# A change to a kernel

A Trainium2 kernel in raw Bass. Each change is traced through the code before it is run; then its result is given, and at the end why.

## The inputs

The reference program's inputs, by name, type and shape:

~~~text
L0_attn_x: float32 [2, 1024, 512]
L0_attn_Wq: float32 [512, 512]
L0_attn_bq: float32 [512]
L0_attn_Bq: float32 [16, 512]
L0_attn_Aq: float32 [512, 16]
L0_attn_Wk: float32 [512, 512]
L0_attn_bk: float32 [512]
L0_attn_Bk: float32 [16, 512]
L0_attn_Ak: float32 [512, 16]
L0_attn_Wv: float32 [512, 512]
L0_attn_bv: float32 [512]
L0_attn_Bv: float32 [16, 512]
L0_attn_Av: float32 [512, 16]
L0_attn_Wo: float32 [512, 512]
L0_attn_bo: float32 [512]
L0_attn_Bo: float32 [16, 512]
L0_attn_Ao: float32 [512, 16]
L0_ffn_Wg: float32 [512, 8]
L0_ffn_W1: float32 [8, 512, 704]
L0_ffn_W3: float32 [8, 512, 704]
L0_ffn_W2: float32 [8, 704, 512]
L0_ffn_sw1: float32 [512, 704]
L0_ffn_sw3: float32 [512, 704]
L0_ffn_sw2: float32 [704, 512]
~~~

## The kernel

This version passes the check below. Parts that the changes do not touch are left out, as marked.

~~~python
from contextlib import ExitStack
import concourse.bass as bass
from concourse import mybir
F32 = mybir.dt.float32
FR = mybir.dt.float32r
BF16 = mybir.dt.bfloat16
U32 = mybir.dt.uint32
ACT = mybir.ActivationFunctionType
ALU = mybir.AluOpType
AX = mybir.AxisListType
P = 128
B, L, D = 2, 1024, 512
T = B * L
NT = T // P
DC = D // P
HEADS = 16
HD = D // HEADS
HG = P // HD
NG = HEADS // HG
RANK = 16
LORA = 8.0 / RANK
SCALE = float(HD) ** -0.5
HALF = 512
KC = L // P
E = 8
CAP = T // E
F = 704
FC = 6
FTAIL = F - 5 * P
EPS = 1e-5
W_ORDER = (2, 0, 1, 3)
SPLIT = ((0, 0), (0, 1), (1, 0))
class Arena:
    def __init__(self, nc, start, end):
        self.nc, self.at, self.end = nc, start, end
    def __call__(self, name, shape, dt):
        size = mybir.dt.size(dt)
        for n in shape[1:]:
            size *= n
        t = self.nc.alloc_sbuf_tensor_at(name, shape, dt, offset=self.at)
        self.at += (size + 31) // 32 * 32
        assert self.at <= self.end, (name, self.at, self.end)
        return t
class Chain:
    def __init__(self, eng, sem, base=0):
        self.eng, self.sem, self.base, self.k = eng, sem, base, 0
    def __call__(self, ins):
        ins.then_inc(self.sem, 1)
        self.k += 1
        self.eng.wait_ge(self.sem, self.base + self.k)
SUMS_AT = 2
SUMS = 7
ADDS = 2 * (SUMS - 1)
RING = 4
WORK, SCORE = 3, 2
def smax_uses(ahead, start=0, stop=HG * HALF // P * 2):
    return [("smax", ahead, hh, qt, n) for hh in range(HG) for qt in range(HALF // P) for n in range(2)][start:stop]
EARLY = (16, 12)
LAST_SMAX = smax_uses(1)[-1]
PRO_USES = smax_uses(1) + [("mrow",)] + smax_uses(2, 0, EARLY[0])
PRO_PLACE = [10, 18, 26]
PRO_PROJ = [(1, 0), (1, 1), (0, 0), (0, 1), (1, 0), (1, 1), (0, 0)]
def half_uses(slot, last):
    odd = slot % 2
    plan = [[] for _ in range(KC)]
    if not (last and slot == 3):
        uses = smax_uses(1, EARLY[odd])
        for kc, n in enumerate((3, 3, 5, 5, 4) if odd else (5, 5, 3, 3)):
            plan[kc] += [uses.pop(0) for _ in range(n)]
        plan[5 if odd else 4].append(("mrow",))
    if not (last and slot >= 2):
        uses = smax_uses(2, 0, EARLY[1 - odd])
        for kc, n in zip(range(KC - 4, KC), (1, 5, 5, 5) if odd else (3, 3, 3, 3)):
            plan[kc] += [uses.pop(0) for _ in range(n)]
    return plan
def half_proj(slot):
    return {2: (1, 0), 4: (1, 1), 6: (0, 0)} if slot % 2 else {0: (0, 1)}
class Half:
    def __init__(self, g, h, last=False):
        self.g, self.h, self.slot, self.last = g, h, h % 4, last
        self.b, self.hf = self.slot // 2, h % 2
        self.first = isinstance(g, int) and g == 0 and h == 0
        self.plan, self.proj = half_uses(self.slot, last), {} if last else half_proj(self.slot)
        self.uses = [u for kc in self.plan for u in kc]
        self.start = len(PRO_USES) + sum(n_uses(i, last) for i in range(h))
        before = len(PRO_USES) if self.first else n_uses(h + 3, last and h > 0)
        self.before = before
    def halves(self, per, plus=0):
        return self.g * (4 * per) + (self.h * per + plus)
    def units(self, per, plus=0):
        return self.g * (2 * per) + (self.h // 2 * per + plus)
    def number(self, j):
        return self.g * GROUP_USES + (self.start + j)
    def bank_before(self, j):
        if j >= WORK:
            return j - WORK
        return max(k for k in range(self.before) if k % WORK == j) - self.before
    def projected(self, plus=0):
        return self.units(4, len(PRO_PROJ) + self.h % 2 + plus)
    def piece(self, kc, hh):
        places = ((kc // 2 * 2, 2), (kc // 2 * 2, 3), (kc // 2 * 2 + 1, 1), (kc // 2 * 2 + 1, 2))
        if (kc, hh) in places and kc // 2 * 2 in self.proj:
            return self.proj[kc // 2 * 2], places.index((kc, hh))
        return None, 0
    def after(self, kc, hh):
        n = len(self.plan[kc])
        return self.plan[kc][(n * hh + HG - 1) // HG:(n * (hh + 1) + HG - 1) // HG]
    def find(self, use):
        return self.uses.index(use)
def n_uses(h, last):
    return sum(len(kc) for kc in half_uses(h % 4, last))
GROUP_USES = sum(n_uses(i, False) for i in range(4))
def all_halves(eng, half, end):
    half(Half(0, 0))
    with eng.Fori(0, NG - 1) as g:
        for h in range(1, 5):
            half(Half(g, h))
    for h in range(1, 4):
        half(Half(NG - 1, h, True))
    end(Half(NG - 1, 4, True))
CONV_BEFORE = {1: ((13, 0),), 2: ((13, 1), (2, 0)), 3: ((13, 2), (2, 1)), 4: ((13, 3), (2, 2)), 5: ((13, 4), (2, 3))}
CONV_OWN = {0: ((13, 5), (2, 4)), 1: ((2, 5),)}
def tail(c):
    return 0 if c < FC - 1 else P - FTAIL
def emit(nc, ctx, x, W, bias, bo, Bm, Am, Wg, W1, W3, W2, sw1, sw3, sw2, out):
    sems = {}
    def sem(name):
        if name not in sems:
            sems[name] = ctx.enter_context(nc.semaphore(name))
        return sems[name]
    bank = [ctx.enter_context(nc.psum_tensor(f"bank{i}", [P, 512], F32))[:] for i in range(8)]
    work, score_bank = bank[0:WORK], bank[WORK:WORK + SCORE]
    pj, ov, dn = bank[5:8]
    wt_d = nc.dram_tensor("wt_d", [4, 2, P, DC, D], F32).ap()
    v_d = nc.dram_tensor("v_d", [T, D], F32).ap()
    attn_d = nc.dram_tensor("attn_d", [D, T], F32).ap()
    xd_d = nc.dram_tensor("xd_d", [E * CAP, D], F32).ap()
    oe_d = nc.dram_tensor("oe_d", [E * CAP, D], F32).ap()
    x_rows = x.rearrange("b l d -> (b l) d")
    out_rows = out.rearrange("b l d -> (b l) d")
    v_rows = v_d.rearrange("(t p) d -> p t d", p=P)
    attn_cols = attn_d.rearrange("(c p) t -> p c t", p=P)
    keep = Arena(nc, (nc.sbuf_base + 31) // 32 * 32, nc.sbuf_usable_end)
    xT = [keep(f"xT{s}", [P, DC, T], FR) for s in ("hi", "lo")]
    ident = keep("ident", [P, P], F32)
    ones32 = keep("ones32", [P, HD], F32)
    wg_raw = keep("wg_raw", [P, DC, E], F32)
    region = keep.at
    att = Arena(nc, region, nc.sbuf_usable_end)
    Qs = [att("Qs0", [P, HG, L], FR)]
    Ks = [att("Ks0", [P, HG, L], FR)]
    plane = [[att(f"plane_{m}{s}", [P, L], FR) for s in ("hi", "lo")] for m in "qk"]
    V = [att(f"V{i}", [P, KC, P], F32) for i in range(2)]
    Wsl = att("Wsl", [P, 2, 2, DC, P], FR)
    bcol = att("bcol", [P, 2], F32)
    mx = [att(f"mx{i}", [P, 16, 2], F32) for i in range(2)]
    nm = att("nm", [P, 16], F32)
    mrow = att("mrow", [16, P], FR)
    rden = att("rden", [P, HALF], F32)
    attn_sb = [att(f"attn_sb{i}", [P, HALF], F32) for i in range(2)]
    overlay = att.at
    Qs.append(att("Qs1", [P, HG, L], FR))
    Ks.append(att("Ks1", [P, HG, L], FR))
    prob = [att(f"prob{i}", [P, HG, HALF], F32) for i in range(RING)]
    psum = att("psum", [P, HG, HALF], F32)
    stp = Arena(nc, overlay, att.at)
    w_raw = [stp(f"w_raw{i}", [P, DC, D], F32) for i in range(2)]
    xin = [stp(f"xin{i}", [P, D], F32) for i in range(4)]
    w_stage = [[stp(f"w_stage{i}{s}", [P, D], FR) for s in ("hi", "lo")] for i in range(2)]
    wv = [stp(f"wv{s}", [P, DC, D], FR) for s in ("hi", "lo")]
    bv_bc = stp("bv_bc", [P, D], F32)
    v_sb = [stp(f"v_sb{i}", [P, D], F32) for i in range(2)]
    lora_a = stp("lora_a", [P, 4, DC, RANK], F32)
    lora_b = stp("lora_b", [P, D], F32)
    lora_at = stp("lora_at", [P, D], F32)
    ffn = Arena(nc, region, nc.sbuf_usable_end)
    rows = ffn("rows", [P, NT, D], F32)
# ... lines 178 to 212 left out
    def f32(ap):
        return ap.bitcast(F32)
    def w_bank(k):
        return bank[(4 if k < 3 * DC else WORK) + k % 2]
    def cols(i, j):
        return bass.ds(i * 512 + j * P, P)
    def up_cols(wd, c):
        return wd.rearrange("(c p) h -> p c h", p=P)[:, :, c * P:min((c + 1) * P, F)]
    @block.sync
    def _(sp):
        def value(e):
            return e if isinstance(e, int) else sp.snap(e)
        for m in range(4):
            sp.dma_start(lora_b[32 * m:32 * m + RANK, :], Bm[m]).then_inc(sem("lora_ld"), 16)
            sp.dma_start(lora_a[:, m], Am[m].rearrange("(c p) r -> p c r", p=P)).then_inc(sem("lora_ld"), 16)
        def load_w(n):
            if n >= 2:
                sp.wait_ge(sem("w_mm"), DC * (n - 1))
            sp.dma_start(w_raw[n % 2][:], W[W_ORDER[n]].rearrange("(c p) d -> p c d", p=P)).then_inc(sem(f"w_ld{n % 2}"), 16)
        def load_x(i):
            for j in range(4):
                if i:
                    sp.wait_ge(sem("x_t"), 4 * i + j - 3)
                sp.dma_start(xin[j][:], x_rows[(4 * i + j) * P:(4 * i + j + 1) * P, :]).then_inc(sem(f"x_ld{j}"), 16)
# ... lines 237 to 246 left out
        def load_slot(c):
            for m in (1, 0):
                for s in range(2):
                    sp.dma_start(f32(Wsl[:, m, s]), wt_d[m, s][:, :, bass.ds(c, P)]).then_inc(sem("qk"[m] + "_ld"), 16)
                sp.dma_start(bcol[:, m:m + 1],
                             bias[m][bass.ds(c, P)].rearrange("(p o) -> p o", o=1)).then_inc(sem("qk"[m] + "_ld"), 16)
        def load_v(b, c):
            sp.dma_start(V[b][:], v_rows[:, b * KC:(b + 1) * KC, bass.ds(c, P)]).then_inc(sem(f"v_ld{b}"), 16)
        def stack(b, m, pair):
            dst, parts = ((Qs[b], (0, 1, 0)), (Ks[b], (0, 0, 1)))[m]
            for hh in (2 * pair, 2 * pair + 1):
                for r, s in enumerate(parts):
                    sp.dma_start(f32(dst[32 * r:32 * r + 32, hh, :]),
                                 f32(plane[m][s][32 * hh:32 * hh + 32, :])).then_inc(sem(f"{'qk'[m]}_stack_{pair}"), 16)
        def put_mrow(b, hf, need):
            sp.wait_ge(sem("wk_done"), need)
            for hh in range(HG):
                sp.dma_start(f32(Qs[b][96:97, hh, hf * HALF:(hf + 1) * HALF]),
                             f32(mrow[4 * hh:4 * hh + 4, :])).then_inc(sem("mrow_ld"), 16)
        def next_mrow(v):
            if ("mrow",) in v.uses:
                put_mrow((v.slot + 1) % 4 // 2, 1 - v.hf, value(v.number(v.find(("mrow",)) + 1)))
        def stack_unit(b, k_need, q_need, v=None):
            sp.wait_ge(sem("pj_done"), k_need)
            stack(b, 1, 0)
            sp.wait_ge(sem("pj_done"), q_need)
            stack(b, 0, 0)
            if v is not None:
                next_mrow(v)
            stack(b, 1, 1)
            stack(b, 0, 1)
# ... lines 278 to 289 left out
        def half(v):
            if v.proj and v.slot % 2 == 0:
                stack_unit(1 - v.b, value(v.projected()), value(v.projected(1)), v)
                c, used = value(v.g * P + (v.h // 4 * P + v.b * P)), value(v.halves(KC))
                if not v.first:
                    sp.wait_ge(sem("pv_done"), used)
                load_v(1 - v.b, c)
            elif v.proj and v.slot == 1:
                c, need = value((v.g + 1) * P), value(v.projected())
                sp.wait_ge(sem("pj_done"), need)
                load_slot(c)
            if not v.proj or v.slot % 2:
                next_mrow(v)
            if not v.first:
                store(v)
        def store(v):
            b, hf = (v.slot + 3) % 4 // 2, 1 - v.hf
            r, need = value(v.g * P), value(v.halves(1, 1))
            sp.wait_ge(sem("at_done"), need)
            sp.dma_start(attn_d[bass.ds(r, P), b * L + hf * HALF:b * L + (hf + 1) * HALF],
                         attn_sb[hf][:]).then_inc(sem(f"at_st{hf}"), 16)
# ... lines 311 to 326 left out
        def load13(wa, wb, c):
            if c < FC - 1:
                da, db = raw13[c % 2][:, 0], raw13[c % 2][:, 1]
            else:
                da, db = raw13[c % 2][:, 0, :, 0:FTAIL], raw13[c % 2][:, 0, :, FTAIL:P]
            sp.dma_start(da, up_cols(wa, c)).then_inc(sem(f"raw13_ld{c % 2}"), 16)
            sp.dma_start(db, up_cols(wb, c)).then_inc(sem(f"raw13_ld{c % 2}"), 16)
        def load2(wc, c):
            sp.dma_start(raw2[c % 2][tail(c):P, :], wc[c * P:min((c + 1) * P, F), :]).then_inc(sem(f"raw2_ld{c % 2}"), 16)
        def load_set(wa, wb, wc, done, chunks):
            for kind, c in chunks:
                name = "conv13" if kind == 13 else "conv2"
                if not (isinstance(done, int) and done + c < 2):
                    need = value(done + (c - 1))
                    sp.wait_ge(sem(name), need)
                if kind == 13:
                    load13(wa, wb, c)
                else:
                    load2(wc, c)
# ... lines 346 to 366 left out
    def _(po):
# ... lines 368 to 372 left out
        def store_w(n):
            m = W_ORDER[n]
            for dc in range(DC):
                k = (n - 1) * DC + dc
                po.wait_ge(sem("w_lo"), k + DC + 1)
                for s in range(2):
                    po.dma_start(wt_d[m, s][:, dc, :], f32(w_stage[k % 2][s][:])).then_inc(sem(f"w_st{k % 2}_{s}"), 16)
        def store_v(i):
            for t in range(4 * i, 4 * i + 4):
                po.wait_ge(sem("v_done"), t + 1)
                po.dma_start(v_d[t * P:(t + 1) * P, :], v_sb[t % 2][:]).then_inc(sem(f"v_st{t % 2}"), 16)
# ... lines 384 to 394 left out
        for i in range(2):
            po.memset(f32(Ks[i][96:97, :, :]), 1.0).then_inc(sem("ks_ones"), 1)
        def sums(v, first):
            if not first:
                po.wait_ge(sem("den_done"), v)
            for kc in range(1, SUMS):
                for p in range(2):
                    pr = slice(2 * p, 2 * p + 2)
                    po.wait_ge(sem("exp_done"), v * (HG * KC) + (HG * kc + 2 * p + 2))
                    if kc > 1:
                        po.wait_ge(sem("sum_done"), v * ADDS + (2 * (kc - 2) + p + 1))
                    po.tensor_tensor(psum[:, pr], (prob[0] if kc == 1 else psum)[:, pr], prob[kc % RING][:, pr],
                                     ALU.add).then_inc(sem("sum_done"), 1)
        sums(0, True)
        with po.Fori(1, 4 * NG) as v:
            sums(v, False)
        po.wait_ge(sem("at_st0"), 16 * (2 * NG + 1))
        po.wait_ge(sem("at_st1"), 16 * (2 * NG + 1))
# ... lines 413 to 420 left out
        po.iota(r3["io"][:], pattern=[[0, NT], [1, E]], base=-E, channel_multiplier=0,
                allow_small_or_imprecise_dtypes=True).then_inc(sem("iota"), 1)
        po.wait_ge(sem("bo_ld"), 16)
        with po.Fori(0, 4) as i:
# ... lines 425 to 430 left out
        for t in range(NT):
            po.indirect_dma_start(out=xd_d, out_offset=bass.IndirectOffsetOnAxis(ap=sidx[:, t:t + 1], axis=0),
                                  in_=rows[:, t, :], in_offset=None, bounds_check=E * CAP - 1,
                                  oob_is_err=False).then_inc(sem("scat"), 16)
        with po.Fori(0, E) as e:
            for i in range(2):
# ... lines 437 to 440 left out
        for t in range(NT):
            if t >= 8:
                po.wait_ge(sem("z_done"), t - 7)
            po.indirect_dma_start(out=got[t % 8][:], out_offset=None, in_=oe_d,
                                  in_offset=bass.IndirectOffsetOnAxis(ap=gidx[:, t:t + 1], axis=0),
                                  bounds_check=E * CAP - 1, oob_is_err=False).then_inc(sem(f"gath{t % 8}"), 16)
    @block.tensor
    def _(pe):
        def split3(dst, lhs, rhs):
            for dc in range(DC):
                for k, (a, b) in enumerate(SPLIT):
                    mm = nc.tensor.matmul(dst, lhs(a, dc), rhs(b, dc), start=dc == 0 and k == 0,
                                          stop=dc == DC - 1 and k == 2)
            return mm
        def turn(dst, src):
            for c in range(DC):
                mm = nc.tensor.transpose(dst[:, c * P:(c + 1) * P], src[:, c * P:(c + 1) * P], ident[:])
            return mm
        pe.sem_inc(sem("o_full"), 2)
        pe.sem_inc(sem("used2"), 2)
        pe.sem_inc(sem("xd_t"), 2)
        pe.wait_ge(sem("const"), 2)
        pe.wait_ge(sem("lora_ld"), 16 * 8)
        for n, m in enumerate(W_ORDER):
            for oc in range(DC):
                mm = nc.tensor.transpose(bank[n][0:RANK, oc * P:(oc + 1) * P], lora_a[:, m, oc, :], ident[:])
            mm.then_inc(sem("a_t"), 1)
        def weights(n, start=0, stop=DC):
            m = W_ORDER[n]
            pe.wait_ge(sem("a_ev"), n + 1)
            pe.wait_ge(sem(f"w_ld{n % 2}"), 16 * (n // 2 + 1))
            for dc in range(start, stop):
                k = n * DC + dc
                dst = w_bank(k)
                if k >= 2:
                    pe.wait_ge(sem("w_lo"), k - 1)
                nc.tensor.matmul(dst, lora_b[32 * m:32 * m + RANK, dc * P:(dc + 1) * P],
                                 lora_at[32 * m:32 * m + RANK, :], start=True, stop=False)
                for oc in range(DC):
                    mm = nc.tensor.matmul(dst[:, oc * P:(oc + 1) * P], w_raw[n % 2][:, oc, dc * P:(dc + 1) * P],
                                          ident[:], start=False, stop=oc == DC - 1)
                mm.then_inc(sem("w_mm"), 1)
        def turn_x(i):
            for j in range(4):
                pe.wait_ge(sem(f"x_ld{j}"), i * 16 + 16)
                if i:
                    pe.wait_ge(sem("x_lo"), i * 4 + (j - 3))
                turn(bank[j], xin[j]).then_inc(sem("x_t"), 1)
        def make_v(i):
            pe.wait_ge(sem("w_lo"), DC)
            for t in range(4 * i, 4 * i + 4):
                pe.wait_ge(sem("x_lo"), t + 1)
                if t >= 2:
                    pe.wait_ge(sem("v_done"), t - 1)
                split3(bank[6 + t % 2], lambda a, dc: xT[a][:, dc, t * P:(t + 1) * P],
                       lambda p, dc: wv[p][:, dc, :]).then_inc(sem("v_mm"), 1)
        weights(0)
        pe.wait_ge(sem("a_ev"), 4)
        turn_x(0)
        weights(1)
        make_v(0)
        turn_x(1)
        weights(2)
        make_v(1)
        for i in (2, 3):
            turn_x(i)
            make_v(i)
        def project_unit(m, ph, b, quarters, n, ld_need):
            if 0 in quarters:
                pe.wait_ge(sem("qk"[m] + "_ld"), ld_need)
                if n is not None:
                    pe.wait_ge(sem("pj_done"), n)
            cols = slice(b * L + ph * HALF, b * L + (ph + 1) * HALF)
            for dc in quarters:
                for k, (a, p) in enumerate(SPLIT):
                    mm = nc.tensor.matmul(pj, Wsl[:, m, a, dc, :], xT[p][:, dc, cols], start=dc == 0 and k == 0,
                                          stop=dc == DC - 1 and k == 2)
            if DC - 1 in quarters:
                mm.then_inc(sem("pj_full"), 1)
        def use(j, kind, slot, nm_need):
            dst = work[j % WORK]
            if kind[0] == "smax":
                _, ahead, hh, qt, part = kind
                b, hf = (slot + ahead) % 4 // 2, (slot + ahead) % 2
                q0 = hf * HALF + qt * P
                mm = nc.tensor.matmul(dst, Qs[b][0:96, hh, q0:q0 + P], Ks[b][0:96, hh, part * 512:part * 512 + 512],
                                      start=True, stop=True)
            else:
                pe.wait_ge(sem("nm_rdy"), nm_need)
                mm = nc.tensor.transpose(dst[0:16, 0:P], nm[:], ident[:])
            mm.then_inc(sem("wk_full"), 1)
        pe.wait_ge(sem("x_lo"), NT)
        for n, (m, ph) in enumerate(PRO_PROJ[:4]):
            project_unit(m, ph, 0, range(DC), n or None, 48)
            weights(3, n, n + 1)
        for n, kind in enumerate(PRO_USES):
            if kind[0] == "smax" and kind[1] == 1 and kind[2] in (0, 2) and kind[3:] == (0, 0):
                pe.wait_ge(sem(f"k_stack_{kind[2] // 2}"), 96)
                pe.wait_ge(sem(f"q_stack_{kind[2] // 2}"), 96)
            if n >= WORK:
                pe.wait_ge(sem("wk_done"), n - WORK + 1)
            use(n, kind, 3, 1)
            if n in PRO_PLACE:
                i = 4 + PRO_PLACE.index(n)
                project_unit(*PRO_PROJ[i], 1, range(DC), i, 48)
        pe.wait_ge(sem("ks_ones"), 2)
        pe.wait_ge(sem("w_lo"), 4 * DC)
        pe.wait_ge(sem("v_done"), NT)
        def score(v, i):
            kc, hh = i // HG, i % HG
            if i >= SCORE:
                pe.wait_ge(sem("exp_done"), v.halves(HG * KC, i - SCORE + 1))
            elif not v.first:
                held = max(k for k in range(HG * KC) if k % SCORE == i)
                pe.wait_ge(sem("exp_done"), v.halves(HG * KC, held + 1 - HG * KC))
            nc.tensor.matmul(score_bank[i % SCORE], Ks[v.b][0:97, hh, kc * P:(kc + 1) * P],
                             Qs[v.b][0:97, hh, v.hf * HALF:(v.hf + 1) * HALF], start=True,
                             stop=True).then_inc(sem("st_full"), 1)
        def values(v, kc):
            pe.wait_ge(sem("exp_done"), v.halves(HG * KC, HG * (kc + 1)))
            b = v.b if kc >= 0 else (v.slot + 3) % 4 // 2
            if kc == 0:
                pe.wait_ge(sem(f"v_ld{b}"), v.g * 16 + (v.h // 4 * 16 + 16))
                if not v.first:
                    pe.wait_ge(sem("ov_read"), v.halves(1))
            for hh in range(HG):
                mm = nc.tensor.matmul(ov[hh * HD:(hh + 1) * HD, :], V[b][:, kc % KC, hh * HD:(hh + 1) * HD],
                                      prob[kc % RING][:, hh, :], start=kc == 0, stop=kc == -1 or kc == KC - 1)
            mm.then_inc(sem("pv_done"), 1)
        def sums(v):
            pe.wait_ge(sem("sum_done"), v.halves(ADDS))
            pe.wait_ge(sem("at_done"), v.halves(1))
            parts = [prob[kc % RING] for kc in range(SUMS, KC)] + [psum]
            for k, part in enumerate(parts):
                for hh in range(HG):
                    mm = nc.tensor.matmul(dn[hh * HD:(hh + 1) * HD, :], ones32[:], part[:, hh, :],
                                          start=k == 0, stop=k == len(parts) - 1)
            mm.then_inc(sem("den_done"), 1)
        def half(v):
            pe.wait_ge(sem("mrow_ld"), v.halves(64, 64))
            j = 0
            for kc in range(KC):
                for i in range(HG):
                    score(v, HG * kc + i)
                    if i == 2 and (kc or not v.first):
                        values(v, kc - 1)
                    if i == 3 and kc == SUMS_AT and not v.first:
                        sums(v)
                    proj, quarter = v.piece(kc, i)
                    if proj:
                        m, ph = proj
                        project_unit(m, ph, (1 + v.b + v.h) % 2, (quarter,), v.projected(ph + 2 * (1 - m) if v.hf else 0),
                                     v.g * 48 + (96 if v.h else 48))
                    for kind in v.after(kc, i):
                        if kind[0] == "smax" and kind[2] in (0, 2) and kind[3:] == (0, 0):
                            unit = v.g * 192 + ((v.h + kind[1]) // 2 * 96 + 96)
                            pe.wait_ge(sem(f"k_stack_{kind[2] // 2}"), unit)
                            pe.wait_ge(sem(f"q_stack_{kind[2] // 2}"), unit)
                        pe.wait_ge(sem("wk_done"), v.number(v.bank_before(j) + 1))
                        use(j, kind, v.slot, v.halves(1, 2))
                        j += 1
        def end(v):
            values(v, -1)
            sums(v)
        all_halves(pe, half, end)
        pe.wait_ge(sem("wk_done"), Half(NG - 1, 4, True).number(0))
        pe.wait_ge(sem("ov_read"), 4 * NG)
        pe.wait_ge(sem("at_done"), 4 * NG + 1)
        pe.wait_ge(sem("wo_ld"), 32)
        pe.wait_ge(sem("wgp_lo"), 1)
        def project(i):
            for j in range(4):
                pe.wait_ge(sem("at_lo"), i * 4 + (j + 3))
                if not isinstance(i, int):
                    pe.wait_ge(sem("y_done"), i * 4 + (j - 1))
                split3(bank[(0, 1, 4, 5)[j]], lambda a, dc: at[j % 2][a][:, dc, :],
                       lambda p, dc: wo[p][:, dc, :]).then_inc(sem("o_full"), 1)
        def turn_x1(i):
            for j in range(4):
                pe.wait_ge(sem("x1_rdy"), i * 4 + (j + 1))
                pe.wait_ge(sem("x1_lo"), i * 4 + (j + 3))
                turn(bank[2 + j % 2], x1b[j]).then_inc(sem("x1_t"), 1)
            pe.wait_ge(sem("x1_lo"), i * 4 + 8)
            pe.wait_ge(sem("lg_ev"), i + 1)
            split3(bank[6], lambda a, dc: wgp[a][:, dc, :],
                   lambda p, dc: xT[p][:, dc, bass.ds(i * 512, 512)]).then_inc(sem("lg_full"), 1)
        project(0)
        with pe.Fori(1, 4) as i:
            project(i)
            turn_x1(i - 1)
        turn_x1(3)
        pe.wait_ge(sem("lg_ev"), 5)
        for t in range(NT):
            mm = nc.tensor.transpose(bank[7][:, t * E:(t + 1) * E], lgT[:, t * P:(t + 1) * P], ident[0:E, 0:E])
        mm.then_inc(sem("rt_mm"), 1)
        pe.wait_ge(sem("rt_const"), 2)
        pe.wait_ge(sem("oh_rdy"), 1)
        nc.tensor.matmul(bank[0][:, 0:P], tri[:], oh_bf[:].rearrange("p t e -> p (t e)"), start=True, stop=True)
        nc.tensor.matmul(bank[1][:, 0:P], allone[:], oh_bf[:].rearrange("p t e -> p (t e)"), start=True,
                         stop=True).then_inc(sem("rt_mm"), 1)
        def ff(q, sets, width, rhs, banks_read):
            def down(c):
                if c == 0:
                    pe.wait_ge(*banks_read)
                pe.wait_ge(sem("hid_lo"), q + (c + 3))
                pe.wait_ge(sem("conv2"), sets + (c + 1))
                p0 = tail(c)
                for i in range(width // P):
                    for k, (a, p) in enumerate(SPLIT):
                        mm = nc.tensor.matmul(bank[4 + i], hid[c % 2][a][p0:P, i * P:(i + 1) * P], w2[p][p0:P, c, :],
                                              start=c == 0 and k == 0, stop=c == FC - 1 and k == 2)
                mm.then_inc(sem("used2"), 1)
            for c in range(FC):
                pe.wait_ge(sem("conv13"), sets + (c + 1))
                pe.wait_ge(sem("h_done"), q + (c + 1))
                mm = split3(bank[2 * (c % 2)][:, 0:width], lambda a, dc: w13[a][:, 2 * c, dc, :], rhs)
                if c < FC - 1:
                    mm = split3(bank[2 * (c % 2) + 1][:, 0:width], lambda a, dc: w13[a][:, 2 * c + 1, dc, :], rhs)
                mm.then_inc(sem("ab_full"), 1)
                if c:
                    down(c - 1)
            down(FC - 1)
        pe.wait_ge(sem("pos_rdy"), 1)
        with pe.Fori(0, 4) as i:
            ff(i * FC, 0, 512, lambda p, dc: xT[p][:, dc, bass.ds(i * 512, 512)],
               (sem("acc_done"), i * 4 + 1))
        pe.wait_ge(sem("h_done"), 4 * FC + 2)
        pe.wait_ge(sem("acc_done"), NT + 1)
        with pe.Fori(0, NT // 4) as i:
            for j in range(4):
                pe.wait_ge(sem(f"xd_ld{j % 2}"), i * 32 + 16 * (j // 2 + 1))
                pe.wait_ge(sem("xd_lo"), i * 4 + (j + 1))
                turn(bank[j], xdi[j % 2]).then_inc(sem("xd_t"), 1)
        pe.wait_ge(sem("xd_lo"), NT + 4)
        with pe.Fori(0, E) as e:
            ff(e * FC + 4 * FC, e * FC + FC, CAP, lambda p, dc: xT[p][:, dc, bass.ds(e * CAP, CAP)],
               (sem("oe_rdy"), e * 2 + 2))
    @block.scalar
    def _(ac):
        ACTV = nc.scalar.activation
        ac.sem_inc(sem("lg_ev"), 1)
        ac.sem_inc(sem("x1_put"), 4)
        ac.sem_inc(sem("oe_rdy"), 2)
        def turned(i, j, src, full, done):
            ac.wait_ge(sem(full[0]), i * 4 + (j + 1 + full[1]))
            ACTV(xT[0][:, :, cols(i, j)], src.rearrange("p (c n) -> p c n", c=DC), ACT.Identity).then_inc(sem(done), 1)
        for n, m in enumerate(W_ORDER):
            ac.wait_ge(sem("a_t"), n + 1)
            ACTV(lora_at[32 * m:32 * m + RANK, :], bank[n][0:RANK, :], ACT.Copy, scale=LORA).then_inc(sem("a_ev"), 1)
        def weights(n, start=0, stop=DC):
            for dc in range(start, stop):
                k = n * DC + dc
                ac.wait_ge(sem("w_mm"), k + 1)
                if k >= DC + 2:
                    ac.wait_ge(sem(f"w_st{k % 2}_0"), 16 * ((k - DC) // 2))
                ACTV(wv[0][:, dc, :] if n == 0 else w_stage[k % 2][0][:], w_bank(k),
                     ACT.Identity).then_inc(sem("w_hi"), 1)
        def turned_x(i):
            for j in range(4):
                turned(i, j, bank[j], ("x_t", 0), "x_hi")
        weights(0)
        turned_x(0)
        weights(1)
        turned_x(1)
        weights(2)
        turned_x(2)
        turned_x(3)
        def plane_hi(m, ph, n, slot_need, stack_need):
            ac.wait_ge(sem("pj_full"), n)
            ac.wait_ge(sem("qk"[m] + "_ld"), slot_need)
            if stack_need is not None:
                for pair in range(HG // 2):
                    ac.wait_ge(sem(f"{'qk'[m]}_stack_{pair}"), stack_need)
            ACTV(plane[m][0][:, ph * HALF:(ph + 1) * HALF], pj, ACT.Identity,
                 bias=bcol[:, m:m + 1]).then_inc(sem("pl_hi"), 1)
        for n, (m, ph) in enumerate(PRO_PROJ[:4]):
            plane_hi(m, ph, n + 1, 48, None)
            weights(3, n, n + 1)
        for i in range(2):
            for s in range(2):
                ac.wait_ge(sem(f"w_st{i}_{s}"), 16 * 6)
            ac.wait_ge(sem(f"v_st{i}"), 16 * NT // 2)
        for n, (m, ph) in enumerate(PRO_PROJ[4:]):
            plane_hi(m, ph, n + 5, 48, 96)
        def half(v):
            for kc in range(KC):
                if kc >= RING or not v.first:
                    ac.wait_ge(sem("pv_done"), v.halves(KC, kc - RING + 1))
                if kc >= RING:
                    ac.wait_ge(sem("sum_done"), v.halves(ADDS, max(2, 2 * (kc - RING))))
                elif not v.first:
                    held = KC - RING + kc
                    if held < SUMS:
                        ac.wait_ge(sem("sum_done"), v.halves(ADDS, 2 * held - ADDS))
                    else:
                        ac.wait_ge(sem("den_done"), v.halves(1))
                for hh in range(HG):
                    i = HG * kc + hh
                    ac.wait_ge(sem("st_full"), v.halves(HG * KC, i + 1))
                    ACTV(prob[kc % RING][:, hh, :], score_bank[i % SCORE], ACT.Exp, scale=SCALE).then_inc(sem("exp_done"), 1)
                    if kc == 0 and hh == HG - 1 and not v.first:
                        take_ov(v)
                    if hh == 2 and kc - 1 in v.proj:
                        m, ph = v.proj[kc - 1]
                        plane_hi(m, ph, v.projected(1 + (ph + 2 * (1 - m) if v.hf else 0)), v.g * 48 + (96 if v.h else 48),
                                 v.units(96, 96 * (1 + v.hf)))
        def take_ov(v):
            hf = 1 - v.hf
            ac.wait_ge(sem("pv_done"), v.halves(KC))
            ac.wait_ge(sem(f"at_st{hf}"), v.g * 32 + (16 * ((v.h - 1) // 2) + 16))
            ACTV(attn_sb[hf][:], ov, ACT.Copy).then_inc(sem("ov_read"), 1)
        all_halves(ac, half, take_ov)
        ac.wait_ge(sem("wgp_zero"), 2)
        ac.wait_ge(sem("wg_ld"), 16)
        ACTV(wgp[0][:, :, 0:E], wg_raw[:], ACT.Identity).then_inc(sem("wgp_hi"), 1)
        def at_hi(i):
            for j in range(4):
                ac.wait_ge(sem(f"at_ld{j % 2}"), i * 32 + 16 * (j // 2 + 1))
                ac.wait_ge(sem("o_full"), i * 4 + (j + 1))
                ACTV(at[j % 2][0][:], at_in[j % 2][:], ACT.Identity).then_inc(sem("at_hi"), 1)
        def x1_hi(i):
            for j in range(4):
                turned(i, j, bank[2 + j % 2], ("x1_t", 0), "x1_hi")
                ACTV(rows[:, bass.ds(i * 4 + j, 1), :].rearrange("p o d -> p (o d)"), x1b[j][:],
                     ACT.Copy).then_inc(sem("x1_put"), 1)
            ac.wait_ge(sem("lg_full"), i + 1)
            ACTV(lgT[:, bass.ds(i * 512, 512)], bank[6][0:E, :], ACT.Copy).then_inc(sem("lg_ev"), 1)
        def root(k, name):
            ac.wait_ge(sem(name + "_var"), k)
            ACTV(ln_s[:], ln_v[:], ACT.Sqrt).then_inc(sem(name + "_root"), 1)
        at_hi(0)
        root(1, "ln1")
        with ac.Fori(1, 4) as i:
            at_hi(i)
            x1_hi(i - 1)
            root(i + 1, "ln1")
        x1_hi(3)
        ac.wait_ge(sem("rt_d"), 1)
        ACTV(r3["ex"][:], r3["d"][:], ACT.Exp).then_inc(sem("rt_ex"), 1)
        def conv(kind, c, sets, need):
            if kind == 13:
                ac.wait_ge(sem(f"raw13_ld{c % 2}"), sets * 96 + 32 * (c // 2 + 1))
                if need is not None:
                    ac.wait_ge(sem("ab_full"), need + (c + 1))
                s0, s1 = 2 * c, min(2 * c + 2, 2 * FC - 1)
                ACTV(w13[0][:, s0:s1], raw13[c % 2][:, 0:s1 - s0], ACT.Identity).then_inc(sem("conv13_hi"), 1)
            else:
                ac.wait_ge(sem(f"raw2_ld{c % 2}"), sets * 48 + 16 * (c // 2 + 1))
                if need is not None:
                    ac.wait_ge(sem("used2"), need + (c + 3))
                ACTV(w2[0][tail(c):P, c], raw2[c % 2][tail(c):P, :], ACT.Identity).then_inc(sem("conv2_hi"), 1)
        def steps(q, width, own, ahead):
            for c in range(FC):
                r, p0 = c % 2, tail(c)
                ac.wait_ge(sem("ab_full"), q + (c + 1))
                ac.wait_ge(sem("hid_lo"), q + (c + 1))
                ACTV(sa[r][p0:P, 0:width], bank[2 * r][0:P - p0, 0:width], ACT.Silu).then_inc(sem("sa_rdy"), 1)
                ac.wait_ge(sem("h_done"), q + (c + 3))
                ac.wait_ge(sem("used2"), q + (c + 1))
                ACTV(hid[r][0][p0:P, 0:width], sa[r][p0:P, 0:width], ACT.Identity).then_inc(sem("hid_hi"), 1)
                for kind, cc in CONV_OWN.get(c, ()) if own else ():
                    conv(kind, cc, *own)
                for kind, cc in CONV_BEFORE.get(c, ()) if ahead else ():
                    conv(kind, cc, *ahead)
        ac.wait_ge(sem("lg_read"), 1)
        ac.wait_ge(sem("x1_put"), NT + 4)
        ac.wait_ge(sem("xd_zero"), 16)
        for c in range(1, FC):
            for kind, cc in CONV_BEFORE[c]:
                conv(kind, cc, 0, None)
        for c in range(2):
            for kind, cc in CONV_OWN[c]:
                conv(kind, cc, 0, None)
        with ac.Fori(0, 3) as i:
            steps(i * FC, 512, None, None)
        steps(3 * FC, 512, None, (1, 3 * FC))
        with ac.Fori(0, NT // 4) as i:
            for j in range(4):
                turned(i, j, bank[j], ("xd_t", 2), "xd_hi")
        def expert(e, first=False, last=False):
            steps(e * FC + 4 * FC, CAP, (e + 1, e * FC + 3 * FC), None if last else (e + 2, e * FC + 4 * FC))
            ac.wait_ge(sem("used2"), e * FC + (5 * FC + 2))
            for i in range(2):
                if not first:
                    ac.wait_ge(sem(f"oe_st{i}"), e * 16)
                ACTV(oe_sb[i][:], bank[4 + i], ACT.Copy).then_inc(sem("oe_rdy"), 1)
        expert(0, first=True)
        with ac.Fori(1, E - 1) as e:
            expert(e)
        expert(E - 1, last=True)
        for k in range(4):
            root(k + 1, "ln2")
    @block.vector
    def _(ve):
        TT, TS, RED = nc.vector.tensor_tensor, nc.vector.tensor_scalar, nc.vector.tensor_reduce
        ve.sem_inc(sem("at_done"), 1)
        ve.sem_inc(sem("y_done"), 2)
        ve.sem_inc(sem("at_lo"), 2)
        ve.sem_inc(sem("x1_lo"), 4)
        ve.sem_inc(sem("xd_lo"), 4)
        ve.sem_inc(sem("h_done"), 2)
        ve.sem_inc(sem("hid_lo"), 2)
        ve.sem_inc(sem("acc_done"), 1)
        for i in range(2):
            ve.sem_inc(sem(f"at_st{i}"), 16)
        def turned(i, j, src, hi, lo):
            ve.wait_ge(sem(hi), i * 4 + (j + 1))
            TT(xT[1][:, :, cols(i, j)], src.rearrange("p (c n) -> p c n", c=DC), f32(xT[0][:, :, cols(i, j)]),
               ALU.subtract).then_inc(sem(lo), 1)
        def weights(n, start=0, stop=DC):
            for dc in range(start, stop):
                k = n * DC + dc
                hi, lo = (wv[s][:, dc, :] if n == 0 else w_stage[k % 2][s][:] for s in range(2))
                ve.wait_ge(sem("w_hi"), k + 1)
                if k >= DC + 2:
                    ve.wait_ge(sem(f"w_st{k % 2}_1"), 16 * ((k - DC) // 2))
                TT(lo, w_bank(k), f32(hi), ALU.subtract).then_inc(sem("w_lo"), 1)
        def turned_x(i):
            for j in range(4):
                turned(i, j, bank[j], "x_hi", "x_lo")
        def make_v(i):
            for t in range(4 * i, 4 * i + 4):
                ve.wait_ge(sem("v_mm"), t + 1)
                if t >= 2:
                    ve.wait_ge(sem(f"v_st{t % 2}"), 16 * (t // 2))
                TT(v_sb[t % 2][:], bank[6 + t % 2], bv_bc[:], ALU.add).then_inc(sem("v_done"), 1)
# ... lines 867 to 877 left out
        def plane_lo(m, ph, n):
            part = slice(ph * HALF, (ph + 1) * HALF)
            ve.wait_ge(sem("pl_hi"), n)
            nc.vector.scalar_tensor_tensor(out=plane[m][1][:, part], in0=pj, scalar=bcol[:, m:m + 1],
                                           in1=f32(plane[m][0][:, part]), op0=ALU.add,
                                           op1=ALU.subtract).then_inc(sem("pj_done"), 1)
        def use(kind, j, n, hf, stack_need):
# ... lines 885 to 889 left out
            else:
                if stack_need is not None:
                    ve.wait_ge(sem("mrow_ld"), stack_need)
                ins = nc.vector.tensor_copy(mrow[:], src[0:16, 0:P])
            ins.then_inc(sem("wk_done"), 1)
            if kind == LAST_SMAX:
                ve.wait_ge(sem("wk_done"), n)
                RED(nm[:], mx[1 - hf][:], AX.X, ALU.max, negate=True).then_inc(sem("nm_rdy"), 1)
        for n, (m, ph) in enumerate(PRO_PROJ[:4]):
            plane_lo(m, ph, n + 1)
# ... lines 900 to 905 left out
        def half(v):
            j = 0
            for kc, uses in enumerate(v.plan):
                for kind in uses:
                    use(kind, j, v.number(j + 1), v.hf, v.halves(64, 64))
                    j += 1
                if kc - 1 in v.proj:
                    m, ph = v.proj[kc - 1]
                    plane_lo(m, ph, v.projected(1 + (ph + 2 * (1 - m) if v.hf else 0)))
                if 3 <= kc < 7 and not v.first:
                    invert(v, kc - 3, kc - 2)
                    if kc == 6:
                        norm_out(v)
        def invert(v, start, stop):
            if start == 0:
                ve.wait_ge(sem("den_done"), v.halves(1))
            for q in range(start, stop):
                nc.vector.reciprocal(rden[:, q * P:(q + 1) * P], dn[:, q * P:(q + 1) * P]).then_inc(sem("rden"), 1)
        def norm_out(v):
            hf = 1 - v.hf
            ve.wait_ge(sem("rden"), v.halves(4))
            ve.wait_ge(sem("ov_read"), v.halves(1))
            TT(attn_sb[hf][:], attn_sb[hf][:], rden[:], ALU.mult).then_inc(sem("at_done"), 1)
        def end(v):
            invert(v, 0, 4)
            norm_out(v)
# ... lines 932 to 934 left out
        def row(t):
            return rows[:, bass.ds(t, 1), :].rearrange("p o d -> p (o d)")
        def at_rest(i, j):
            ve.wait_ge(sem("at_hi"), i * 4 + (j + 1))
            TT(at[j % 2][1][:], at_in[j % 2][:], f32(at[j % 2][0][:]), ALU.subtract).then_inc(sem("at_lo"), 1)
        def scale_of(link, k, name):
            for j in range(4):
                ins = nc.vector.bn_aggr(mv[:, j], st6[:, j])
            link(ins)
            TS(ln_v[:], mv[:, :, 1], EPS, None, ALU.add).then_inc(sem(name + "_var"), 1)
            ve.wait_ge(sem(name + "_root"), k)
            link(nc.vector.reciprocal(ln_r[:], ln_s[:]))
            link(TT(ln_t[:], ln_r[:], ln_r[:], ALU.mult))
            link(TT(ln_t[:], ln_t[:], ln_v[:], ALU.mult))
            link(TS(ln_t[:], ln_t[:], -0.5, 1.5, ALU.mult, ALU.add))
            link(TT(ln_r[:], ln_r[:], ln_t[:], ALU.mult))
        def tiles(i, link):
            at_rest(i, 0)
            at_rest(i, 1)
            for j in range(4):
                ve.wait_ge(sem("o_full"), i * 4 + (j + 3))
                ve.wait_ge(sem("xb_rdy"), i * 4 + (j + 1))
                TT(yb[j][:], bank[(0, 1, 4, 5)[j]], xr[j % 2][:], ALU.add).then_inc(sem("y_done"), 1)
                if j < 2:
                    at_rest(i, j + 2)
                ve.wait_ge(sem("y_done"), i * 4 + (j + 3))
                link(nc.vector.bn_stats(st6[:, j], yb[j][:]))
        def norm(i, link):
            scale_of(link, i + 1, "ln1")
            for j in range(4):
                ve.wait_ge(sem("x1_put"), i * 4 + (j + 1))
                TS(x1b[j][:], yb[j][:], mv[:, j, 0:1], ln_r[:, j:j + 1], ALU.subtract, ALU.mult).then_inc(sem("x1_rdy"), 1)
        def x1_rest(i):
            for j in range(4):
                turned(i, j, bank[2 + j % 2], "x1_hi", "x1_lo")
# ... lines 970 to 980 left out
        def over_e(t):
            return t[:].unsqueeze(2).to_broadcast([P, NT, E])
        def by_t(b):
            return b[:, 0:P].rearrange("p (t e) -> p t e", e=E)
        link = Chain(ve, sem("rt_chain"))
        ve.wait_ge(sem("rt_mm"), 1)
# ... lines 987 to 1021 left out
        def conv(kind, c, sets):
            if kind == 13:
                ve.wait_ge(sem("conv13_hi"), sets * FC + (c + 1))
                s0, s1 = 2 * c, min(2 * c + 2, 2 * FC - 1)
                TT(w13[1][:, s0:s1], raw13[c % 2][:, 0:s1 - s0], f32(w13[0][:, s0:s1]), ALU.subtract).then_inc(sem("conv13"), 1)
            else:
                ve.wait_ge(sem("conv2_hi"), sets * FC + (c + 1))
                p0 = tail(c)
                TT(w2[1][p0:P, c], raw2[c % 2][p0:P, :], f32(w2[0][p0:P, c]), ALU.subtract).then_inc(sem("conv2"), 1)
        def steps(q, width, own, ahead):
            for c in range(FC):
# ... lines 1033 to 1037 left out
                TT(hid[r][1][p0:P, 0:width], sa[r][p0:P, 0:width], f32(hid[r][0][p0:P, 0:width]),
                   ALU.subtract).then_inc(sem("hid_lo"), 1)
                for kind, cc in CONV_OWN.get(c, ()) if own is not None else ():
                    conv(kind, cc, own)
                for kind, cc in CONV_BEFORE.get(c, ()) if ahead is not None else ():
                    conv(kind, cc, ahead)
        def add_shared(i):
            ve.wait_ge(sem("used2"), i * FC + (FC + 2))
            for j in range(4):
                TT(row(i * 4 + j), bank[4 + j], row(i * 4 + j), ALU.add).then_inc(sem("acc_done"), 1)
# ... lines 1048 to 1080 left out
_INS = ["L0_attn_x"] + [f"L0_attn_{k}{m}" for m in "qkvo" for k in "WbBA"] + [
    "L0_ffn_Wg", "L0_ffn_W1", "L0_ffn_W3", "L0_ffn_W2", "L0_ffn_sw1", "L0_ffn_sw3", "L0_ffn_sw2"]
_OUTS = [((B, L, D), "float32")]
def build(nc, args):
    by_name = dict(zip(_INS + ["out"], args))
    per = {k: [by_name[f"L0_attn_{k}{m}"] for m in "qkvo"] for k in "WbBA"}
    ff = [by_name[f"L0_ffn_{n}"] for n in ("Wg", "W1", "W3", "W2", "sw1", "sw3", "sw2")]
    with ExitStack() as ctx:
        emit(nc, ctx, by_name["L0_attn_x"], per["W"], per["b"][:3], per["b"][3], per["B"], per["A"], *ff, by_name["out"])
def kernel(**inputs):
# ... lines 1091 to 1093 left out
    from concourse.bass_utils import run_bass_kernel_spmd as _run
    nc = _bacc.Bacc("TRN2", target_bir_lowering=False, num_devices=1)
    arrays, args = {}, []
    for name in _INS:
        a = _np.ascontiguousarray(inputs[name])
        arrays[f"in_{name}_dram"] = a
        args.append(nc.dram_tensor(f"in_{name}_dram", a.shape, _mybir.dt.from_np(a.dtype), kind="ExternalInput").ap())
    for i, (shape, dtype) in enumerate(_OUTS):
        dt = _mybir.dt.from_np(_np.dtype(dtype))
        args.append(nc.dram_tensor(f"out_{i}_dram", shape, dt, kind="ExternalOutput").ap())
    build(nc, args)
    r = _run(nc, [arrays], core_ids=[0])
    return r.results[0]["out_0_dram"]
~~~

## The check

Each version is built for the chip and then run in the instruction-level simulator with its race detector on. The run must end, and the outputs must be finite and agree with the reference within bounds. A version can fail by a data race, a semaphore race, a deadlock, NaN or inf, wrong values, a read of memory that it has not written, or a refusal by the build. The simulator fills memory that was never written with NaN and refuses most reads of bytes that still belong to an earlier tile.

## Change 1, to the kernel above

~~~diff
--- before.py
+++ after.py
@@ -49,7 +49,7 @@
         self.k += 1
         self.eng.wait_ge(self.sem, self.base + self.k)
 SUMS_AT = 2
-SUMS = 7
+SUMS = 6
 ADDS = 2 * (SUMS - 1)
 RING = 4
 WORK, SCORE = 3, 2
@@ -567,15 +567,18 @@
                 mm = nc.tensor.matmul(ov[hh * HD:(hh + 1) * HD, :], V[b][:, kc % KC, hh * HD:(hh + 1) * HD],
                                       prob[kc % RING][:, hh, :], start=kc == 0, stop=kc == -1 or kc == KC - 1)
             mm.then_inc(sem("pv_done"), 1)
-        def sums(v):
-            pe.wait_ge(sem("sum_done"), v.halves(ADDS))
-            pe.wait_ge(sem("at_done"), v.halves(1))
-            parts = [prob[kc % RING] for kc in range(SUMS, KC)] + [psum]
+        def sums(v, parts, first, last):
             for k, part in enumerate(parts):
                 for hh in range(HG):
                     mm = nc.tensor.matmul(dn[hh * HD:(hh + 1) * HD, :], ones32[:], part[:, hh, :],
-                                          start=k == 0, stop=k == len(parts) - 1)
-            mm.then_inc(sem("den_done"), 1)
+                                          start=first and k == 0, stop=last and k == len(parts) - 1)
+            return mm
+        def late_sums(v):
+            pe.wait_ge(sem("at_done"), v.halves(1))
+            sums(v, [prob[kc % RING] for kc in range(SUMS, KC)], True, False).then_inc(sem("late_done"), 1)
+        def early_sums(v):
+            pe.wait_ge(sem("sum_done"), v.halves(ADDS))
+            sums(v, [psum], False, True).then_inc(sem("den_done"), 1)
         def half(v):
             pe.wait_ge(sem("mrow_ld"), v.halves(64, 64))
             j = 0
@@ -584,8 +587,10 @@
                     score(v, HG * kc + i)
                     if i == 2 and (kc or not v.first):
                         values(v, kc - 1)
+                    if i == 3 and kc == 0 and not v.first:
+                        late_sums(v)
                     if i == 3 and kc == SUMS_AT and not v.first:
-                        sums(v)
+                        early_sums(v)
                     proj, quarter = v.piece(kc, i)
                     if proj:
                         m, ph = proj
@@ -601,7 +606,8 @@
                         j += 1
         def end(v):
             values(v, -1)
-            sums(v)
+            late_sums(v)
+            early_sums(v)
         all_halves(pe, half, end)
         pe.wait_ge(sem("wk_done"), Half(NG - 1, 4, True).number(0))
         pe.wait_ge(sem("ov_read"), 4 * NG)
@@ -733,7 +739,7 @@
                     if held < SUMS:
                         ac.wait_ge(sem("sum_done"), v.halves(ADDS, 2 * held - ADDS))
                     else:
-                        ac.wait_ge(sem("den_done"), v.halves(1))
+                        ac.wait_ge(sem("late_done"), v.halves(1))
                 for hh in range(HG):
                     i = HG * kc + hh
                     ac.wait_ge(sem("st_full"), v.halves(HG * KC, i + 1))
~~~

### Trace

1. The diff, hunk by hunk:
   - `SUMS` 7 → 6, so `ADDS` 12 → 10. This touches the Pool adds into `psum`, the `sum_done` counts and the PE part list.
   - PE `sums(v)` becomes a helper with `first`/`last` flags. `late_sums` reads `prob[2]`, `prob[3]` into `dn` (bank 7) and increments the new `late_done`. `early_sums` reads `psum` into `dn` and increments `den_done`.
   - `half` on PE: `late_sums` at kc 0, i 3; `early_sums` at kc 2, i 3.
   - `end` on PE: both calls, in that order.
   - ACT: the ring wait for held ≥ SUMS moves from `den_done` to `late_done`.

   Below, n = 4g + h is the number of the current half, so `v.halves(1)` is n.

2. Is each probability tile summed exactly once? Pool runs `for kc in range(1, SUMS)`, now kc 1..5, starting from `prob[0]`, so `psum` holds kc 0..5. PE takes `range(6, 8)`: indices 6 % 4 = 2 and 7 % 4 = 3. Together these cover kc 0..7 with no gap and no duplicate. Pool makes 5 × 2 = 10 increments per half, equal to `ADDS`. Its inner wait for kc 5, p 1 is v·10 + 2·3 + 2 = v·10 + 8, the count after the kc 4 adds. The counts agree.

3. ACT ring, within a half (kc ≥ 4), wait `sum_done` ≥ 10n + max(2, 2(kc−4)):
   - kc 4 overwrites `prob[0]`, last read by Pool in the kc 1 adds: 2 needed, 2 waited.
   - kc 5 overwrites `prob[1]`, also read in the kc 1 adds: 2.
   - kc 6 overwrites `prob[2]`, read in the kc 2 adds: 4.
   - kc 7 overwrites `prob[3]`, read in the kc 3 adds: 6.

   The PE value reads are covered by `pv_done` ≥ 8n + kc − 3. At kc 7 that is 8n + 4, which includes values of kc 3.

4. ACT ring, across halves (kc < 4, not first), held = 4 + kc:
   - kc 0, held 4: `sum_done` ≥ 10n + 8 − 10 = 10(n−1) + 8, the count after the kc 4 adds.
   - kc 1, held 5: 10n + 10 − 10 = 10n, after the kc 5 adds, which now are Pool's last.
   - kc 2, held 6: 6 < 6 is false, so `late_done` ≥ n.
   - kc 3, held 7: `late_done` ≥ n.

   Could `late_done` = n arrive before the reads of half n−1's tiles? `late_sums` runs once in each of halves 1..n, so its n-th increment is the one in half n. It sits on the last of eight matmuls. The Trainium skill's TensorE page states that matmuls start and complete in program order, so both `prob[2]` and `prob[3]` have been read. Value reads need `pv_done` ≥ 8n − 1 at kc 2 and 8n at kc 3, which are values of kc 6 and 7. The overwrites are ordered.

5. Are the tiles written before `late_sums` reads them? At kc 0, i 2 PE executes `values(v, -1)`, whose first line waits `exp_done` ≥ 32n + 4·0 = 32n. All 32 exponentials of half n−1 are done. `late_sums` follows at i 3 on the same queue, and ACT cannot replace slots 2 or 3 before `late_done` ≥ n. The early call at kc 2 does not touch `prob` at all, so slots already overwritten by then do no harm.

6. `dn` is now written two key chunks earlier. Can VectorE still be reading it for an older half? `late_sums` waits `at_done` ≥ n. The semaphore starts at 1 through `ve.sem_inc(sem("at_done"), 1)`, and `norm_out` adds 1 in each half from 1 on. Before half n begins on VectorE there have been n−1 of these, giving n. Thus the wait covers the output of data half n−2, computed in VectorE's half n−1. `norm_out` itself waits `rden` ≥ 4 per half, so all four `reciprocal` reads of `dn` completed. For n = 1 the wait is 1, from the initial increment. For `end`, n = 16: 1 + 15 = 16. No bank 7 overlap arises there.

   On the other side, the new reads by `invert(v, 0, 1)` wait `den_done` ≥ n, incremented only by `early_sums`, after both writes. A partly accumulated bank is never read.

7. Does the split accumulation keep its partial sum? In late, `start=first and k == 0` is true for the first part in each of the four 32-partition outputs. The second part uses start False. Early uses start False and stop True. The skill's PSUM page says `first_mm` clears bits over one bank × the quadrants written, and a later matmul without it adds where the bit is set. Each hh owns its quadrant, so one hh's start cannot clear another's. Between kc 0 and kc 2 PE writes `work` (banks 0–2), scores (3–4), `pj` (5) and `ov` (6), none of them bank 7. Stop False on the late group has no clearing effect. The partial sum survives.

8. `psum` reuse. `early_sums` waits `sum_done` ≥ 10n, all adds through half n−1. Pool's `sums(v, False)` waits `den_done` ≥ v before its first add overwrites `psum`, i.e. the early matmuls for half v−1 completed. Pool cannot run ahead, and its cores are gated by semaphores between dependent adds. At the end, 10 · 16 = 160 is reachable.

9. Might the earlier `at_done` wait hang? PE at half n, kc 0 waits for VectorE's `norm_out` of half n−1, placed at kc 6. That needs `wk_full` for uses PE issued in half n−1, `pl_hi` from projections also issued there, `den_done` ≥ n−1 from PE's kc 2 of half n−1, and `ov_read` ≥ n−1 from ACT's kc 0 of half n−1. Its `mrow_ld` need is 64(n−1) + 64, already met when PE entered half n−1. Nothing there asks for half n on PE. The `use` body is partly left out, but its printed waits fit this.

   ACT's kc 2 of half n waits `late_done`; PE reaches kc 0, i 3 after score 3, which needs `exp_done` 32n + 2, available from ACT's kc 0. ACT's kc 0 and 1 need only Pool adds for half n−1 and `pv_done` up to 8n − 2, already issued. PE at kc 2, i 3 needs score 11, hence `exp_done` 32n + 10, which ACT gives after `late_done`. Pool then starts half n, and ACT's kc 4 gets its 2 adds. No cycle closes.

10. Did ACT rely on the removed `den_done` wait elsewhere? ACT writes `prob`, planes and `attn_sb`, not `psum` or `dn`. `attn_sb` uses `at_st`. After the loops ACT first waits `wgp_zero` and `wg_ld`; PE itself waits `at_done` ≥ 17 before the FFN phase, and Pool waits both `at_st` semaphores at 16·9 = 144. Completion of both stores implies the last normalization, hence the last `den_done`. The zeroing lines are left out, but their position relative to these waits is not altered by the diff.

11. Names and legality: `sem("late_done")` is created lazily and has one incrementing engine, PE, with ACT as sole waiter. The waits are monotone. Operands are the earlier ones: fp32 `ones32`, `prob` and `psum` slices, 512 columns into a single bank. `sums` returns `mm`, so `.then_inc` attaches to a matmul. No SBUF is added. The total of semaphores cannot be formed from the printed lines; growth is one.

12. Weighing: no fault was found. The riskiest new access is the early write of `dn` at kc 0, closed by `pe.wait_ge(sem("at_done"), v.halves(1))` at the head of `late_sums`; next is ACT's reuse of slots 2 and 3, closed by `late_done` ≥ n. The numerical change is only a different fp32 summation order. The forecast is that the version passes.

Verdict before the run: it passes the check (chance of passing: 92 in 100).

### Result

The version passed the check.

## Why change 1 passed

A near version deadlocked:

~~~text
DeadlockException: Deadlock detected!
simulate(): machine quiescent with 8 timeline(s) still parked — deadlock:
  Core 0: PE waits for ACT, ACT waits for PE.
  The program has branches, so an instruction said to be still to come may never run.
  Core 0: PE is stuck at I-2023 (Matmult, kernel.py:556): exp_done (Sem161) is 36 and must be >= 37. ACT I-5067 (Activation, kernel.py:740) adds 1 on each pass of its loop, and ACT is stuck in that loop at I-5094; 223 more instructions would add to it.
[cut]
~~~

From that version to this one (the hunks that bear on the fault; one other is left out):

~~~diff
--- before.py
+++ after.py
@@ -50,5 +50,5 @@
         self.eng.wait_ge(self.sem, self.base + self.k)
 SUMS_AT = 2
-SUMS = 5
+SUMS = 6
 ADDS = 2 * (SUMS - 1)
 RING = 4
@@ -568,13 +568,16 @@
                                       prob[kc % RING][:, hh, :], start=kc == 0, stop=kc == -1 or kc == KC - 1)
             mm.then_inc(sem("pv_done"), 1)
-        def sums(v):
-            pe.wait_ge(sem("sum_done"), v.halves(ADDS))
-            pe.wait_ge(sem("at_done"), v.halves(1))
-            parts = [prob[kc % RING] for kc in range(SUMS, KC)] + [psum]
+        def sums(v, parts, first, last):
             for k, part in enumerate(parts):
                 for hh in range(HG):
                     mm = nc.tensor.matmul(dn[hh * HD:(hh + 1) * HD, :], ones32[:], part[:, hh, :],
-                                          start=k == 0, stop=k == len(parts) - 1)
-            mm.then_inc(sem("den_done"), 1)
+                                          start=first and k == 0, stop=last and k == len(parts) - 1)
+            return mm
+        def late_sums(v):
+            pe.wait_ge(sem("at_done"), v.halves(1))
+            sums(v, [prob[kc % RING] for kc in range(SUMS, KC)], True, False).then_inc(sem("late_done"), 1)
+        def early_sums(v):
+            pe.wait_ge(sem("sum_done"), v.halves(ADDS))
+            sums(v, [psum], False, True).then_inc(sem("den_done"), 1)
         def half(v):
             pe.wait_ge(sem("mrow_ld"), v.halves(64, 64))
@@ -585,6 +588,8 @@
                     if i == 2 and (kc or not v.first):
                         values(v, kc - 1)
+                    if i == 3 and kc == 0 and not v.first:
+                        late_sums(v)
                     if i == 3 and kc == SUMS_AT and not v.first:
-                        sums(v)
+                        early_sums(v)
                     proj, quarter = v.piece(kc, i)
                     if proj:
@@ -734,5 +740,5 @@
                         ac.wait_ge(sem("sum_done"), v.halves(ADDS, 2 * held - ADDS))
                     else:
-                        ac.wait_ge(sem("den_done"), v.halves(1))
+                        ac.wait_ge(sem("late_done"), v.halves(1))
                 for hh in range(HG):
                     i = HG * kc + hh
~~~

The tightest place is ACT's ring wait across halves. With `SUMS = 6`, held tiles 6 and 7 sit in slots 2 and 3, so ACT stops at kc 2 of half n after 32n + 8 exponentials. `early_sums` comes only after score 11, which needs `exp_done` ≥ 32n + 10, so a `den_done` wait there would close a cycle. What keeps it right is `late_sums(v)` at `i == 3 and kc == 0`, paired with `ac.wait_ge(sem("late_done"), v.halves(1))`. PE gets there after score 3, which needs 32n + 2, and ACT's kc 0 supplies 32n + 4.

The near version shows the cycle. With `SUMS = 5`, held 5 is already in the `else` branch, so ACT waits for `den_done` at kc 1 after 32n + 4 exponentials: 36 for n = 1. Score 6 needs 32 + 6 − 2 + 1 = 37, exactly the message's pair, while `sums(v)` stands after score 11. The message does not name ACT's semaphore, but the code leaves only `den_done` ≥ 1: at 36 exponentials ACT stands between kc 0 and its first one of kc 1, and PE, parked at score 6, has already supplied the `pv_done` and `st_full` counts wanted there, while `at_st0` starts at 16 and the kc 1 wait on `pv_done` is lower still.

The split is sound by the code's waits and the Trainium skill's PSUM rule: `start` clears bits only in the quadrants it writes, and a later matmul without it adds where the bit is set. `at_done` guards the earlier `dn` write.

On a chip. No chip run of this version is shown, and a pass in the simulator leaves that open.

The trace in hindsight. The forecast was right. Step 9 decided it, by setting score 3 (32n + 2) and score 11 (32n + 10) against what ACT can supply; steps 4, 6 and 7 closed the slot reuse, the `dn` reuse and the kept partial sum.

Step 9 has one false claim: "ACT's kc 0 and 1 need only Pool adds for half n−1 and `pv_done` up to 8n − 2". ACT's kc 0 also runs `take_ov`, which waits `pv_done` ≥ 8n and `at_st`, and some halves run `plane_hi` at kc 1. The value 8n comes from `values(v, -1)` after score 2, which needs 32n + 1, so no cycle follows.

Step 9 leaned on the partly unseen `use`, step 10 on left-out zeroing lines, and step 11 left the semaphore total open. The pass settles these for the simulator.

To carry over. When a change moves more tiles of a ring onto a consumer's later release, compare the producer's count at its first blocked slot with the count the consumer's queue needs before it reaches that release. If a sum is split to release slots earlier, check also the guard on the accumulator's previous readers and that only the first part clears it.
